# A change to a kernel

A Trainium2 kernel in raw Bass. Each change is traced through the code before it is run; then its result is given, and at the end why.

## The inputs

The reference program's inputs, by name, type and shape:

~~~text
x: float32 [64, 64, 128]
ctx_1024: float32 [64, 64, 128]
itok_BxS2_0_2047: int32 [64, 64]
mask_BxSxS2_bf1: bool [64, 64, 64]
g_xattn: float32 [4]
g_ffn: float32 [4]
L0_xattn_Wq: float32 [128, 128]
L0_xattn_bq: float32 [128]
L0_xattn_Wk: float32 [128, 128]
L0_xattn_bk: float32 [128]
L0_xattn_Wv: float32 [128, 128]
L0_xattn_bv: float32 [128]
L0_xattn_Wo: float32 [128, 128]
L0_xattn_bo: float32 [128]
L0_ffn_w_gate: int32 [384, 128]
L0_ffn_w_up: int32 [384, 128]
L0_ffn_w_down: int32 [128, 384]
L1_xattn_Wk: float32 [128, 128]
L1_xattn_bk: float32 [128]
L1_xattn_Wq: float32 [128, 128]
L1_xattn_bq: float32 [128]
L1_xattn_Wv: float32 [128, 128]
L1_xattn_bv: float32 [128]
L1_xattn_Wo: float32 [128, 128]
L1_xattn_bo: float32 [128]
L1_ffn_router_w: float32 [128, 8]
L1_ffn_router_b: float32 [8]
L1_ffn_w1: float32 [8, 128, 256]
L1_ffn_w2: float32 [8, 128, 256]
L1_ffn_w3: float32 [8, 256, 128]
L2_xattn_W_q: float32 [128, 128]
L2_xattn_b_q: float32 [128]
L2_xattn_W_k: float32 [128, 128]
L2_xattn_b_k: float32 [128]
L2_xattn_W_v: float32 [128, 128]
L2_xattn_b_v: float32 [128]
L2_xattn_W_o: float32 [128, 128]
L2_xattn_b_o: float32 [128]
L2_ffn_w_fc: float32 [512, 128]
L2_ffn_b_fc: float32 [512]
L2_ffn_w_proj: float32 [128, 512]
L2_ffn_b_proj: float32 [128]
L3_xattn_Wq: float32 [128, 128]
L3_xattn_bq: float32 [128]
L3_xattn_Wk: float32 [128, 128]
L3_xattn_bk: float32 [128]
L3_xattn_Wv: float32 [128, 128]
L3_xattn_bv: float32 [128]
L3_xattn_Wo: float32 [128, 128]
L3_xattn_bo: float32 [128]
L3_ffn_gate_w: float32 [512, 128]
L3_ffn_up_w: float32 [512, 128]
L3_ffn_down_w: float32 [128, 512]
L3_ffn_s_in: float32 [1]
L3_ffn_s_in_down: float32 [1]
~~~

## The kernel

This version passes the check below. Parts that the changes do not touch are left out, as marked.

~~~python
from contextlib import ExitStack
import concourse.bass as bass
from concourse import mybir
F32 = mybir.dt.float32
BF16 = mybir.dt.bfloat16
I32 = mybir.dt.int32
U32 = mybir.dt.uint32
U8 = mybir.dt.uint8
ALU = mybir.AluOpType
ACT = mybir.ActivationFunctionType
AX = mybir.AxisListType
P = 128
B, S, D = 64, 64, 128
T = B * S // P
NS = 2
IT = T // NS
H, HD = 16, 8
RG, HL = 4, 4
VW = HD + 1
SCALE = HD ** -0.5
MASKED = 2.0 ** 100
F0, F0C = 384, 3
E, CAP, EH = 8, 1024, 256
HALF = CAP // 2
SLOTS = E * CAP
F2 = 512
Q32, Q16 = 32, 16
XW, QW = NS * D, NS * (D + F2)
QMAX = 3 * F2
EXPONENT = 0x7F800000
WARM_UP = 16
STAGES = 8
LN_AFTER = {0: 0, 1: 1, 2: 2, 4: 3, 5: 4, 6: 5}
C_ID, C_TRI, C_ONE, C_DUP, C_CAUSAL = 0, 128, 256, 384, 512
C_PAR, C_PAIR, C_REV, C_EPS, C_HALF = 576, 578, 580, 588, 590
C_SIX = 591
C_END = 593
def flamingo(nc, x_d, ctx_d, mask_d, gx_d, gf_d, attn_d, f0_d, moe_d, f2_d, f3_d, const_d, out_d):
    def attention_order(eng, half):
        half(0, 0, 1, 0, None, None, None)
        half(1, 0, 2, 1, 0, None, None)
        half(0, 1, 2, 1, 0, 0, None)
        with eng.Fori(0, IT - 3) as j:
            half(1, j + 1, j + 3, j + 2, j + 1, j, j)
            half(0, j + 2, j + 3, j + 2, j + 1, j + 1, j)
        half(1, IT - 2, None, IT - 1, IT - 2, IT - 3, IT - 3)
        half(0, IT - 1, None, IT - 1, IT - 2, IT - 2, IT - 3)
        half(1, IT - 1, None, None, IT - 1, IT - 2, IT - 2)
        half(0, None, None, None, IT - 1, IT - 1, IT - 2)
        half(1, None, None, None, None, IT - 1, IT - 1)
        half(0, None, None, None, None, None, IT - 1)
    def ffn_order(eng, half):
        half(0, 0, None, None, None, None)
        half(1, 0, 0, None, None, None)
        half(0, 1, 0, 0, None, None)
        half(1, 1, 1, 0, 0, None)
        with eng.Fori(0, IT - 2) as j:
            half(0, j + 2, j + 1, j + 1, j, j)
            half(1, j + 2, j + 2, j + 1, j + 1, j)
        half(0, None, IT - 1, IT - 1, IT - 2, IT - 2)
        half(1, None, None, IT - 1, IT - 1, IT - 2)
        half(0, None, None, None, IT - 1, IT - 1)
        half(1, None, None, None, None, IT - 1)
    def pair_order(eng, step):
        step(0, 0, None, None, None)
        step(1, 1, None, 0, None)
        step(2, 2, 0, 1, None)
        with eng.Fori(0, IT - 3) as j:
            step(j + 3, j + 3, j + 1, j + 2, j)
        step(IT, None, IT - 2, IT - 1, IT - 3)
        step(IT + 1, None, IT - 1, None, IT - 2)
        step(IT + 2, None, None, None, IT - 1)
    with ExitStack() as stack:
        def sb(name, shape, dt=F32):
            return stack.enter_context(nc.sbuf_tensor(name, shape, dt))
        def sem(name):
            return stack.enter_context(nc.semaphore(name))
        def sems(name):
            return [sem(f"{name}{s}") for s in range(NS)]
        slots_d = [nc.dram_tensor(f"slots{k}", [SLOTS, D], F32, kind="Internal").ap() for k in range(2)]
        eo_d = nc.dram_tensor("expert_out", [SLOTS, D], F32, kind="Internal").ap()
        cst = sb("cst", [P, C_END])
        ident, tri, ones = cst[:, C_ID:C_ID + P], cst[:, C_TRI:C_TRI + P], cst[:, C_ONE:C_ONE + P]
        one_row = cst[0:1, C_ONE:C_ONE + P]
        parity = cst[:, C_PAR:C_PAR + 2]
        pair = cst[:, C_PAIR:C_PAIR + 2]
        rev = cst[:, C_REV:C_REV + E]
        eps2 = cst[:, C_EPS:C_EPS + 2]
        neg_half = cst[:, C_HALF:C_HALF + 1]
        six, twelve = cst[:, C_SIX:C_SIX + 1], cst[:, C_SIX + 1:C_SIX + 2]
        ident_b = sb("ident_b", [P, P], BF16)
        dup_b = sb("dup_b", [S, P], BF16)
# ... lines 93 to 104 left out
        amask_u8 = big[0:S, 0:1024].bitcast(U8)
        amask_f = xn_all[0:S, 0:B * S]
        amask = sb("amask", [S, B * S], BF16)
        wq, wk, wv, wo = ([sb(f"w{n}{l}", [D, D]) for l in range(4)] for n in "qkvo")
        bq, bk, bv = ([sb(f"b{n}{l}", [D, 1]) for l in range(4)] for n in "qkv")
        bo = [sb(f"bo{l}", [1, D]) for l in range(4)]
        bkp = [sb(f"bkp{l}", [D, 2]) for l in range(4)]
        y_bias = [sb(f"y_bias{l}", [1, D]) for l in range(4)]
        y_bias_b = [sb(f"y_bias_b{l}", [P, D]) for l in range(4)]
        w_raw = big[:, 1024:2176].bitcast(I32).rearrange("p (n c d) -> p n c d", n=3, c=F0C)
        w_rawf = big[:, 2176:3328].rearrange("p (n c d) -> p n c d", n=3, c=F0C)
        w0T = sb("w0T", [P, 3, F0C, P])
        tg0_127 = sb("tg0_127", [P, 1])
# ... lines 118 to 132 left out
        unscale = sb("unscale", [P, 3])
        xn = [sb(f"xn{s}", [P, D]) for s in range(NS)]
        xnT = [sb(f"xnT{s}", [D, P]) for s in range(NS)]
        bst = [sb(f"bst{s}", [P, 6]) for s in range(NS)]
        mv = [sb(f"mv{s}", [P, 2]) for s in range(NS)]
        ctxt = [sb(f"ctxt{s}", [D, 2, 2, S]) for s in range(NS)]
        kT = [sb(f"kT{s}", [D, 2, P]) for s in range(NS)]
        vbd = [sb(f"vbd{s}", [P, 2 * H * VW]) for s in range(NS)]
        qbd = [sb(f"qbd{s}", [D, P, 2]) for s in range(NS)]
        rowmax = [sb(f"rowmax{s}", [P, H]) for s in range(NS)]
        sm = [sb(f"sm{s}", [P, 2 * 512]) for s in range(NS)]
        pr = [sb(f"pr{s}", [P, 2, 512]) for s in range(NS)]
        rden = [sb(f"rden{s}", [P, H]) for s in range(NS)]
# ... lines 146 to 152 left out
        zero = hT_both[:, :, :, :].rearrange("p s c n -> p (s c n)")
        q_in = zero[:, 0:QW]
        q_r = sb("q_r", [P, QMAX])
        q_m = sb("q_m", [P, QMAX])
        bst_all = q_m[:, 0:T * 6]
        q_out = sb("q_out", [P, QW], BF16)
        q_s = sb("q_s", [P, 4, QMAX // Q16])
        gs_w = sb("gs_w", [P, QMAX // Q16])
        gscale = sb("gscale", [P, QW // Q16])
        xq = [q_out[:, s * D:(s + 1) * D] for s in range(NS)]
        hq = [q_out[:, XW + s * F2:XW + (s + 1) * F2] for s in range(NS)]
        hid_in = [q_in[:, XW + s * F2:XW + (s + 1) * F2] for s in range(NS)]
        sc_all = sb("sc_all", [P, T * E])
# ... lines 166 to 183 left out
        ps = stack.enter_context(nc.psum_tensor("ps", [P, 8, 512], F32))
        def bank(s, n):
            return ps[:, 4 * s + n, :]
        def bank_b(s, n):
            return ps[:, 4 * s + n, :].bitcast(BF16)
# ... lines 189 to 195 left out
        rstd_first = sem("rstd_first")
        wmax_ready, mask_ready = sem("wmax_ready"), sem("mask_ready")
        mv0 = sem("mv0")
        xn_ready, xnT_psum, xnT_ready, y_ready, x_done = (sems(n) for n in ("xn_ready", "xnT_psum", "xnT_ready", "y_ready", "x_done"))
        stats_ready, aggr_ready, mv_ready, rstd_ready = (sems(n) for n in ("stats_ready", "aggr_ready", "mv_ready", "rstd_ready"))
        x_biased = sems("x_biased")
        ctxt_ready, kv_psum, kv_ready, q_psum, qbd_ready = (sems(n) for n in ("ctxt_ready", "kv_psum", "kv_ready", "q_psum", "qbd_ready"))
        s_psum, rowmax_ready, sm_ready, smT_psum, p_ready = (sems(n) for n in ("s_psum", "rowmax_ready", "sm_ready", "smT_psum", "p_ready"))
        o_psum, rden_ready, o_ready, oT_psum, oT_ready = (sems(n) for n in ("o_psum", "rden_ready", "o_ready", "oT_psum", "oT_ready"))
        gu_psum, gate_ready, h0_ready = (sems(n) for n in ("gu_psum", "gate_ready", "h0_ready"))
        h_psum, hid_ready, hqT_psum, hqT_ready = (sems(n) for n in ("h_psum", "hid_ready", "hqT_psum", "hqT_ready"))
        quant_step, quotients, clip_step, clipped, q_ready = (sems(n) for n in (
            "quant_step", "quotients", "clip_step", "clipped", "q_ready"))
# ... lines 209 to 221 left out
        def _(sp):
            sp.dma_start(cst[:, :], const_d).then_inc(const_in, 16)
            sp.dma_start(xn_all[:, :].rearrange("p (t d) -> p t d", d=D),
                         ctx_d.rearrange("b s d -> (b s) d").rearrange("(t p) d -> p t d", p=P)).then_inc(ctx_in, 16)
            sp.dma_start(x_sb[:, :].rearrange("p (t d) -> p t d", d=D),
                         x_d.rearrange("b s d -> (b s) d").rearrange("(t p) d -> p t d", p=P)).then_inc(x_in, 16)
            for l in range(4):
                for dst, src in zip((wq, wk, wv, wo), attn_d[l][0:4]):
                    sp.dma_start(dst[l][:, :], src).then_inc(attn_in, 16)
                for dst, src in zip((bq, bk, bv), attn_d[l][4:7]):
                    sp.dma_start(dst[l][:, :], src.rearrange("(p a) -> p a", a=1)).then_inc(attn_in, 16)
                sp.dma_start(bo[l][:, :], attn_d[l][7].rearrange("(a n) -> a n", a=1)).then_inc(attn_in, 16)
            for n in range(2):
# ... lines 235 to 247 left out
            def load_weights(p, e):
                for n in range(2):
                    sp.dma_start(ew[p][:, n, :], moe_d[2 + n].rearrange("e d h -> d e h")[:, bass.ds(e, 1), :].rearrange("d e h -> d (e h)")
                                 ).then_inc(ew_in[p], 16)
                sp.dma_start(ew[p][:, 2, :].rearrange("p (c d) -> p c d", d=D),
                             moe_d[4].rearrange("e (c p) d -> p (e c) d", p=P)[:, bass.ds(2 * e, 2), :]).then_inc(ew_in[p], 16)
            def load_slots(s, e):
                for k in range(2):
                    sp.dma_start(ga[s][k].rearrange("p (c d) -> p c d", d=D),
                                 slots_d[k].rearrange("(n p) d -> p n d", p=P)[:, bass.ds(8 * e + 4 * s, 4), :]).then_inc(slots_in[s], 16)
            def store_eo(s, e):
                sp.wait_ge(eo_ready[s], e + 2)
                sp.dma_start(eo_d.rearrange("(n p) d -> p n d", p=P)[:, bass.ds(8 * e + 4 * s, 4), :],
                             eo_sb[:, bass.ds((2 * e + s) * HALF, HALF)].rearrange("p (c d) -> p c d", d=D)).then_inc(eo_stored[s], 16)
# ... lines 262 to 266 left out
            def expert(e, p, more_slots, more_weights):
                if more_slots:
                    for s in range(NS):
                        sp.wait_ge(gT_psum[s], e + 1)
                        load_slots(s, e + 1)
                if more_weights:
                    for s in range(NS):
                        sp.wait_ge(eo_psum[s], e + 1)
                    load_weights(p, e + 2)
                for s in range(NS):
                    store_eo(s, e)
# ... lines 278 to 290 left out
        def _(pe):
# ... lines 292 to 314 left out
            def warm_up(to):
                for _ in range(WARM_UP):
                    nc.tensor.matmul(to, ident_b[:, :], ones_b[:, :].unsqueeze(1).broadcast_to([P, 4, P]), start=True, stop=True)
            def turn_xn(k, i, s):
                pe.wait_ge(xn_ready[s], IT * k + i + 1)
                nc.tensor.transpose(bank(s, 0)[:, 0:P], xn[s][:, :], ident).then_inc(xnT_psum[s], 1)
            def attention(l):
                k = 2 * l
                def half(x, new, further, ahead, other, old, oldest):
                    y = 1 - x
                    if old is not None:
                        pe.wait_ge(p_ready[x], IT * l + old + 1)
                    if new is not None:
                        turn_xn(k, new, x)
                        pe.wait_ge(ctxt_ready[x], IT * l + new + 1)
                        nc.tensor.matmul(bank(x, 1)[:, 0:P], wk[l][:, :], ctxt[x][:, :, 0, :], start=True, stop=True)
                        for b in range(2):
                            twice = ctxt[x][:, b, :, :].rearrange("d r q -> d (r q)")
                            last = nc.tensor.matmul(bank(x, 1)[:, (1 + b) * P:(2 + b) * P], twice, wv[l][:, :], start=True, stop=True)
                        last.then_inc(kv_psum[x], 1)
                        pe.wait_ge(xnT_ready[x], IT * k + new + 1)
                        nc.tensor.matmul(bank(x, 0)[:, P:2 * P], wq[l][:, :], xnT[x][:, :], start=True, stop=True).then_inc(q_psum[x], 1)
                    if old is not None:
                        if oldest is None:
                            warm_up(bank(x, 2))
                        for b in range(2):
                            for r in range(RG):
                                heads = vbd[x][:, b * H * VW + r * 4 * VW:b * H * VW + (r + 1) * 4 * VW].rearrange("p (a h w) -> p a h w", a=2, h=2)
                                dst = bank(x, 2)[b * S:(b + 1) * S, r * 4 * VW:(r + 1) * 4 * VW].rearrange("p (a h w) -> p a h w", a=2, h=2)
                                probs = pr[x][:, b, r * P:(r + 1) * P].rearrange("p (q h) -> p h q", h=2)
                                for h2 in range(2):
                                    last = nc.tensor.matmul(dst[:, :, h2, :], probs[:, h2, :], heads[:, :, h2, :], start=True, stop=True,
                                                            skip_group_check=True)
                        last.then_inc(o_psum[x], 1)
                    if other is not None:
                        pe.wait_ge(sm_ready[y], IT * l + other + 1)
                        for b in range(2):
                            for r in range(RG):
                                c = (2 * r + b) * P
                                last = nc.tensor.transpose(bank(y, b)[:, r * P:(r + 1) * P], sm[y][:, c:c + P], ident)
                        last.then_inc(smT_psum[y], 1)
                    if old is not None:
                        pe.wait_ge(o_ready[x], IT * l + old + 1)
                        nc.tensor.transpose(bank(y, 3)[:, 0:P], o_sb[x][:, :], ident).then_inc(oT_psum[x], 1)
                    if new is not None:
                        pe.wait_ge(qbd_ready[x], IT * l + new + 1)
                        pe.wait_ge(kv_ready[x], IT * l + new + 1)
                        if oldest is not None:
                            pe.wait_ge(x_done[y], IT * k + oldest + 1)
                        for b in range(2):
                            for r in range(RG):
                                if b == 0 and l == 1:
                                    lowered = amask[:, bass.ds((new * NS + x) * 2 * S, 2 * S)].rearrange("q (b k) -> q b k", b=2).unsqueeze(2).broadcast_to([S, 2, 2, S])
                                    nc.tensor.matmul(bank(x, r)[:, 0:4 * S], dup_b[:, :], lowered, start=True, stop=False, skip_group_check=True)
                                rows = slice(32 * r, 32 * r + 32)
                                last = nc.tensor.matmul(bank(x, r)[:, 2 * b * S:(2 * b + 2) * S],
                                                        qbd[x][rows, b * S:(b + 1) * S, :].rearrange("d q h -> d (q h)"),
                                                        kT[x][rows, :, b * S:(b + 1) * S], start=(l != 1), stop=True, skip_group_check=True,
                                                        tile_position=(32 * r, 0))
                        last.then_inc(s_psum[x], 1)
                    if old is not None:
                        pe.wait_ge(oT_ready[x], IT * l + old + 1)
                        nc.tensor.matmul(bank(y, 3)[:, P:2 * P], oT[x][:, :], wo[l][:, :], start=True, stop=True).then_inc(y_ready[x], 1)
                attention_order(pe, half)
            attention(0)
            def ffn0(x, then, ahead, now, last_one, older):
# ... lines 381 to 383 left out
                if now is not None:
                    if last_one is None:
                        warm_up(bank(x, 3))
                    pe.wait_ge(xnT_ready[x], IT * 1 + now + 1)
                    for n in range(2):
                        for c in range(F0C):
# ... lines 390 to 400 left out
            def router(x, then, ahead, now, last_one, older):
                if ahead is not None:
                    turn_xn(3, ahead, 1 - x)
                if now is not None:
                    pe.wait_ge(xnT_ready[x], IT * 3 + now + 1)
                    pe.wait_ge(x_done[x], IT * 3 + now)
                    nc.tensor.matmul(bank(x, 3)[:, 0:E], xnT[x][:, :], rw[:, :], start=True, stop=False)
                    nc.tensor.matmul(bank(x, 3)[:, 0:E], one_row, rb[:, :], start=False, stop=True).then_inc(y_ready[x], 1)
# ... lines 409 to 489 left out
        def _(act):
            act.dma_start(g_sb[:, 0:4], gx_d.rearrange("(a n) -> a n", a=1).broadcast_to([P, 4])).then_inc(small_in, 16)
            act.dma_start(g_sb[:, 4:8], gf_d.rearrange("(a n) -> a n", a=1).broadcast_to([P, 4])).then_inc(small_in, 16)
            act.dma_start(rw[:, :], moe_d[0]).then_inc(small_in, 16)
            act.dma_start(rb[:, :], moe_d[1].rearrange("(a n) -> a n", a=1)).then_inc(small_in, 16)
            act.dma_start(brow[:, 0:F2], f2_d[1].rearrange("(a n) -> a n", a=1).broadcast_to([3, F2])).then_inc(small_in, 16)
            act.dma_start(brow[:, F2:F2 + D], f2_d[3].rearrange("(a n) -> a n", a=1).broadcast_to([3, D])).then_inc(small_in, 16)
            for n in range(2):
                act.dma_start(s_io[:, n:n + 1], f3_d[3 + n].rearrange("(a n) -> a n", a=1).broadcast_to([P, 1])).then_inc(small_in, 16)
            act.wait_ge(small_in, 16 * 8)
            nc.scalar.activation(tg[:, :], g_sb[:, :], ACT.Tanh).then_inc(act_prep, 1)
            for g in range(T // 4):
                act.wait_ge(ctxT_psum, g + 1)
                nc.scalar.activation(ctxT[:, 4 * g * P:4 * (g + 1) * P], ps[:, g % 2, :], ACT.Copy).then_inc(ctxT_ready, 1)
            def empty_xnT(k, i, s):
                act.wait_ge(xnT_psum[s], IT * k + i + 1)
                nc.scalar.activation(xnT[s][:, :], bank(s, 0)[:, 0:P], ACT.Copy).then_inc(xnT_ready[s], 1)
            def attention(l):
                k = 2 * l
                def half(x, new, further, ahead, other, old, oldest):
                    y = 1 - x
                    if new is not None:
                        empty_xnT(k, new, x)
                        act.wait_ge(kv_psum[x], IT * l + new + 1)
                        for a in range(2):
                            nc.scalar.activation(kT[x][:, a, :], bank(x, 1)[:, 0:P], ACT.Identity, scale=pair[:, a:a + 1], bias=bkp[l][:, a:a + 1])
                        if old is not None:
                            act.wait_ge(o_psum[x], IT * l + old + 1)
                        for a in range(2):
                            part = slice(a * S, (a + 1) * S)
                            dst = vbd[x][part, :].rearrange("p (r a h w) -> p a r h w", a=2, h=2, w=VW)[:, a, :, :, 0:HD]
                            src = bank(x, 1)[part, P:3 * P].rearrange("p (r a h w) -> p a r h w", a=2, h=2, w=HD)[:, a, :, :, :]
                            last = nc.scalar.activation(dst, src, ACT.Copy)
                        last.then_inc(kv_ready[x], 1)
                    if other is not None:
                        act.wait_ge(smT_psum[y], IT * l + other + 1)
                        nc.scalar.activation(pr[y][:, :, :], ps[:, 4 * y:4 * y + 2, :], ACT.Exp, scale=SCALE).then_inc(p_ready[y], 1)
                    if old is not None:
                        act.wait_ge(oT_psum[x], IT * l + old + 1)
                        nc.scalar.activation(oT[x][:, :], bank(y, 3)[:, 0:P], ACT.Copy).then_inc(oT_ready[x], 1)
                attention_order(act, half)
            def load_table(func):
                nc.scalar.activation(g_sb[:, 0:1], tg[:, 0:1], func)
            act.wait_ge(dve_prep, 2)
            attention(0)
            def ffn0(x, then, ahead, now, last_one, older):
                if ahead is not None:
                    empty_xnT(1, ahead, 1 - x)
                if now is not None:
                    act.wait_ge(gu_psum[x], now + 1)
                    nc.scalar.activation(gate[x][:, 0:F0], bank(x, 1)[:, 0:F0], ACT.Silu, scale=1.0 / 127.0).then_inc(gate_ready[x], 1)
# ... lines 541 to 544 left out
            def router(x, then, ahead, now, last_one, older):
                if ahead is not None:
                    empty_xnT(3, ahead, 1 - x)
# ... lines 548 to 602 left out
        def _(pool):
# ... lines 604 to 616 left out
            def lay_context(s, t):
                src = ctxT[:, bass.ds(t * P, P)].rearrange("d (b q) -> d b q", b=2).unsqueeze(2).broadcast_to([D, 2, 2, S])
                nc.gpsimd.tensor_copy(ctxt[s][:, :, :, :], src).then_inc(ctxt_ready[s], 1)
            nc.gpsimd.tensor_copy(ctxT[:, T * P:(T + NS) * P], ctxT[:, 0:NS * P]).then_inc(pool_prep, 1)
            for s in range(NS):
                lay_context(s, s)
            pool.wait_ge(pool_prep, NS + 2 * NS + 1)
            def rstd(k, i, s):
                t = i * NS + s
                pool.wait_ge(mv_ready[s], IT * LN_AFTER[k] + i + 1)
                nc.gpsimd.tensor_tensor(rstd_all[:, bass.ds(t, 1)], mv_all[:, bass.ds(2 * t + 1, 1)], neg_half, ALU.pow).then_inc(rstd_ready[s], 1)
            def take_rows(s, i):
                t = i * NS + s
                nc.gpsimd.tensor_copy(row_now[s][:, :], row_g[:, :, bass.ds(t, 1)].rearrange("p k a -> p (k a)")).then_inc(row_ready[s], 1)
            def gather(s):
                for k in range(2):
                    nc.gpsimd.indirect_dma_start(
                        got[s][:, k, :], None, eo_d, bass.IndirectOffsetOnAxis(ap=row_now[s][:, k:k + 1].bitcast(U32), axis=0),
                        bounds_check=SLOTS - 1, oob_is_err=False).then_inc(got_in[s], 16)
            def mixed_rstd(s, i):
                pool.wait_ge(mixed[s], i + 1)
                t = i * NS + s
                nc.gpsimd.tensor_tensor(rstd_all[:, bass.ds(t, 1)], mv_all[:, bass.ds(2 * t + 1, 1)], neg_half, ALU.pow).then_inc(rstd_moe[s], 1)
            def attention(l):
                def half(x, new, further, ahead, other, old, oldest):
                    if l == 2 and further is not None:
                        take_rows(1 - x, further)
                        pool.wait_ge(row_ready[1 - x], further + 1)
                    if new is not None:
                        xt = x_sb[:, bass.ds((new * NS + x) * D, D)]
                        pool.wait_ge(xn_ready[x], IT * 2 * l + new + 1)
                        nc.gpsimd.tensor_tensor(xt, xt, y_bias_b[l][:, :], ALU.add).then_inc(x_biased[x], 1)
                        if l == 2 and further is not None:
                            gather(1 - x)
                        pool.wait_ge(kv_psum[x], IT * l + new + 1)
                        lay_context(x, new * NS + NS + x)
                    if l == 2 and further is not None:
                        mixed_rstd(1 - x, further)
                    if oldest is not None:
                        rstd(2 * l, oldest, 1 - x)
                def half_without_rstd(x, new, further, ahead, other, old, oldest):
                    half(x, new, further, ahead, other, old, None)
                attention_order(pool, half if 2 * l in LN_AFTER else half_without_rstd)
            pool.wait_ge(dve_prep, 2)
            attention(0)
            def after_ffn(k):
                def half(x, then, ahead, now, last_one, older):
                    if older is not None:
                        rstd(k, older, x)
                return half
            pool.wait_ge(mask_in, 16)
            causal = cst[0:S, C_CAUSAL:C_CAUSAL + S].unsqueeze(1).broadcast_to([S, B, S])
            mask3 = amask_f.rearrange("q (b k) -> q b k", k=S)
            nc.gpsimd.tensor_copy(amask_f, amask_u8[:, :]).then_inc(mask_ready, 1)
            pool.wait_ge(mask_ready, 1)
            nc.gpsimd.tensor_tensor(mask3, mask3, causal, ALU.mult).then_inc(mask_ready, 1)
            pool.wait_ge(mask_ready, 2)
            nc.gpsimd.tensor_scalar(amask[:, :], amask_f, -1.0, MASKED, ALU.add, ALU.mult).then_inc(mask_ready, 1)
            pool.wait_ge(mask_ready, 3)
            pool.wait_ge(wmax_ready, 1)
            nc.gpsimd.partition_all_reduce(w_amax[:, :], w_max[:, :], P, bass.bass_isa.ReduceOp.max).then_inc(wamax_ready, 1)
            pool.wait_ge(wamax_ready, 1)
            ffn_order(pool, after_ffn(1))
            attention(1)
# ... lines 681 to 705 left out
            def after_pair(c, x, h, px, ph):
                if ph is not None:
                    for s in range(NS):
                        rstd(5, ph, s)
# ... lines 710 to 712 left out
        def _(dve):
            v = nc.vector
            prep = [0]
            def then(ins):
                prep[0] += 1
                ins.then_inc(prep_step, 1)
                dve.wait_ge(prep_step, prep[0])
# ... lines 720 to 726 left out
            STEP = 8
# ... lines 728 to 736 left out
            def counted(sem, base):
                count = [0]
                def link(ins):
                    count[0] += 1
                    ins.then_inc(sem, 1)
                    dve.wait_ge(sem, base + count[0])
                return link
            def blocks(a, width):
                return a.rearrange("p (n w) -> p n w", w=width)
            def over(a, width):
                return a.unsqueeze(2).broadcast_to([P, a.shape[1], width])
            BLOCK_STEPS, BLOCK_WEIGHT_STEPS = 3, 4
            def block_exponents(src, c, link):
                link(v.tensor_reduce(c, blocks(src, Q32), AX.X, ALU.max, apply_absolute_value=True))
                link(v.tensor_scalar(c.bitcast(I32), c.bitcast(I32), EXPONENT, None, ALU.bitwise_and))
                link(v.tensor_scalar(c, c, 2.0 ** -126, None, ALU.max))
            def block_lift(src, r, c):
                return v.scalar_tensor_tensor(blocks(r, Q32), over(c, Q32), 1.5 * 2.0 ** 20, blocks(src, Q32), ALU.mult, ALU.add)
            def block_lower(r, dst, c):
                return v.scalar_tensor_tensor(blocks(dst, Q32), over(c, Q32), -1.5 * 2.0 ** 20, blocks(r, Q32), ALU.mult, ALU.add)
            FP4_STEPS, FP4_WEIGHT_STEPS = 14, 16
            def fp4_scales(nb, gs, link):
                sc, c, sc8, inv = (q_s[:, n, nb] for n in range(4))
                link(v.scalar_tensor_tensor(sc, sc, 1.0 / 6.0, gs, ALU.mult, ALU.mult))
                link(v.tensor_scalar(sc, sc, 448.0, None, ALU.min))
                link(v.tensor_scalar(c.bitcast(I32), sc.bitcast(I32), EXPONENT, None, ALU.bitwise_and))
                link(v.tensor_scalar(c, c, 2.0 ** -6, None, ALU.max))
                link(v.scalar_tensor_tensor(sc, c, 1.5 * 2.0 ** 20, sc, ALU.mult, ALU.add))
                link(v.scalar_tensor_tensor(sc8, c, -1.5 * 2.0 ** 20, sc, ALU.mult, ALU.add))
                link(v.tensor_scalar(inv, sc8, 2.0 ** -9, None, ALU.max))
                link(v.reciprocal(inv, inv))
                link(v.scalar_tensor_tensor(inv, inv, 1.0 + 2.0 ** -22, gs, ALU.mult, ALU.mult))
            def fp4_quotients(src, r, m, inv, link):
                link(v.tensor_tensor(blocks(r, Q16), blocks(src, Q16), over(inv, Q16), ALU.mult))
                link(v.tensor_scalar(m.bitcast(I32), r.bitcast(I32), EXPONENT, None, ALU.bitwise_and))
                link(v.tensor_scalar(m, m, 1.0, None, ALU.max))
                link(v.scalar_tensor_tensor(r, m, 1.5 * 2.0 ** 22, r, ALU.mult, ALU.add))
            def fp4_round(r, m):
                return v.scalar_tensor_tensor(r, m, -1.5 * 2.0 ** 22, r, ALU.mult, ALU.add)
# ... lines 776 to 789 left out
            def norm(k, i, s, to=None):
                t = i * NS + s
                if k == 0:
                    dve.wait_ge(rstd_first, 1)
                elif k == 4:
                    dve.wait_ge(rstd_moe[s], i + 1)
                else:
                    dve.wait_ge(rstd_ready[s], IT * LN_AFTER[k - 1] + i + 1)
                mean, rs = mv_all[:, bass.ds(2 * t, 1)], rstd_all[:, bass.ds(t, 1)]
                v.tensor_scalar(xn[s][:, :] if to is None else to, x_sb[:, bass.ds(t * D, D)], mean, rs, ALU.subtract, ALU.mult).then_inc(xn_ready[s], 1)
                if k == 3:
                    v.tensor_scalar(xn_all[:, bass.ds(t * D, D)], x_sb[:, bass.ds(t * D, D)], mean, rs, ALU.subtract, ALU.mult).then_inc(xn_kept, 1)
            def residual(k, i, s, gain, through):
                t = i * NS + s
                xt = x_sb[:, bass.ds(t * D, D)]
                dve.wait_ge(y_ready[s], IT * k + i + 1)
                v.scalar_tensor_tensor(xt, bank(through, 3)[:, P:2 * P], gain, xt, ALU.mult, ALU.add).then_inc(x_done[s], 1)
            def statistics(k, i, s):
                if k not in LN_AFTER:
                    return
                t = i * NS + s
                n = IT * LN_AFTER[k] + i + 1
                dve.drain()
                v.bn_stats(bst[s][:, :], x_sb[:, bass.ds(t * D, D)]).then_inc(stats_ready[s], 1)
                dve.drain()
                v.bn_aggr(mv[s][:, :], bst[s][:, :]).then_inc(aggr_ready[s], 1)
                dve.wait_ge(aggr_ready[s], n)
                v.tensor_tensor(mv_all[:, bass.ds(2 * t, 2)], mv[s][:, :], eps2, ALU.add).then_inc(mv_ready[s], 1)
            def mix(s, i):
# ... lines 819 to 830 left out
                dve.wait_ge(mix_aggr[s], i + 1)
                v.tensor_tensor(mv_all[:, bass.ds(2 * t, 2)], mv[s][:, :], eps2, ALU.add).then_inc(mixed[s], 1)
            def attention(l):
                k = 2 * l
                def half(x, new, further, ahead, other, old, oldest):
                    y = 1 - x
                    if new is not None:
                        dve.wait_ge(q_psum[x], IT * l + new + 1)
                        v.scalar_tensor_tensor(qbd[x][:, :, :], bank(x, 0)[:, P:2 * P].unsqueeze(2).broadcast_to([D, P, 2]), bq[l][:, :],
                                               parity.unsqueeze(1).broadcast_to([D, P, 2]), ALU.add, ALU.mult).then_inc(qbd_ready[x], 1)
                    if old is not None:
                        n = IT * l + old + 1
                        dve.wait_ge(o_psum[x], n)
                        o3 = bank(x, 2)[:, 0:H * VW].rearrange("p (h w) -> p h w", w=VW)
                        v.reciprocal(rden[x][:, :], o3[:, :, HD]).then_inc(rden_ready[x], 1)
                        dve.wait_ge(rden_ready[x], n)
                        v.tensor_tensor(o_sb[x][:, :].rearrange("p (h w) -> p h w", w=HD), o3[:, :, 0:HD],
                                        rden[x][:, :].unsqueeze(2).broadcast_to([P, H, HD]), ALU.mult).then_inc(o_ready[x], 1)
                    if oldest is not None:
                        dve.wait_ge(x_biased[y], IT * l + oldest + 1)
                        residual(k, oldest, y, tg[:, l:l + 1], x)
                        statistics(k, oldest, y)
                    if ahead is not None:
                        norm(k, ahead, y)
                    if l == 2 and further is not None:
                        mix(y, further)
                    if new is not None:
                        n = IT * l + new + 1
                        dve.wait_ge(s_psum[x], n)
                        sc = ps[:, 4 * x:4 * x + 4, 0:4 * S].rearrange("p r (g k) -> p r g k", k=S)
                        v.tensor_reduce(rowmax[x][:, :].rearrange("p (r g) -> p r g", r=RG), sc, AX.X, ALU.max).then_inc(rowmax_ready[x], 1)
                        dve.wait_ge(rowmax_ready[x], n)
                        v.tensor_tensor(sm[x][:, :].rearrange("p (r g k) -> p r g k", r=RG, k=S), sc,
                                        rowmax[x][:, :].rearrange("p (r g) -> p r g", r=RG).unsqueeze(3).broadcast_to([P, RG, 4, S]),
                                        ALU.subtract).then_inc(sm_ready[x], 1)
                norm(k, 0, 0)
                attention_order(dve, half)
            attention(0)
            def ffn0(x, then, ahead, now, last_one, older):
                y = 1 - x
                if last_one is not None:
# ... lines 872 to 881 left out
            dve.wait_ge(blk_in, 16 * 5)
            v.tensor_reduce(w_max[:, :], w_blk[:, 2:5, :], AX.X, ALU.max, apply_absolute_value=True).then_inc(wmax_ready, 1)
            ffn_order(dve, ffn0)
            attention(1)
            def router(x, then, ahead, now, last_one, older):
                y = 1 - x
                if last_one is not None:
                    dve.wait_ge(y_ready[y], IT * 3 + last_one + 1)
                    v.tensor_copy(sc_all[:, bass.ds((last_one * NS + y) * E, E)], bank(y, 3)[:, 0:E]).then_inc(x_done[y], 1)
                if then is not None:
                    if now is not None:
                        dve.wait_ge(xnT_psum[x], IT * 3 + now + 1)
                    norm(3, then, x)
# ... lines 895 to 898 left out
            def link(ins):
                steps[0] += 1
                ins.then_inc(route_step, 1)
                dve.wait_ge(route_step, steps[0])
            def te(a):
                return a.rearrange("p (t e) -> p t e", e=E)
            def over_e(a):
                return a.unsqueeze(2).broadcast_to([P, T, E])
# ... lines 907 to 1026 left out
            def ffn3(c, x, h, px, ph):
# ... lines 1028 to 1042 left out
                if px is not None or ph is not None:
                    before = slice(0 if px is not None else XW, QW if ph is not None else XW)
                    dve.wait_ge(clipped[1], c)
                    v.scalar_tensor_tensor(blocks(q_out[:, before], Q16), blocks(q_r[:, before], Q16), 6.0,
                                           over(q_s[:, 2, before.start // Q16:before.stop // Q16], Q16), ALU.subtract, ALU.mult).then_inc(q_ready[1], 1)
                if quantises:
                    fp4_scales(nb, gscale[:, nb], link)
                    fp4_quotients(q_in[:, span], q_r[:, span], q_m[:, span], q_s[:, 3, nb], link)
                    fp4_round(q_r[:, span], q_m[:, span]).then_inc(quotients[1], 1)
                if ph is not None:
                    for s in range(NS):
                        residual(7, ph, s, unscale[:, 2:3], s)
            pair_order(dve, ffn3)
_ATTN = [[f"L{l}_xattn_{n}" for n in (
# ... lines 1057 to 1059 left out
_MOE = ["L1_ffn_router_w", "L1_ffn_router_b", "L1_ffn_w1", "L1_ffn_w2", "L1_ffn_w3"]
_F2 = ["L2_ffn_w_fc", "L2_ffn_b_fc", "L2_ffn_w_proj", "L2_ffn_b_proj"]
_F3 = ["L3_ffn_gate_w", "L3_ffn_up_w", "L3_ffn_down_w", "L3_ffn_s_in", "L3_ffn_s_in_down"]
_OUT = (64, 64, 128)
def _constants():
# ... lines 1065 to 1067 left out
    c[:, C_ID:C_ID + P] = np.eye(P)
    c[:, C_TRI:C_TRI + P] = p[:, None] <= p[None, :]
    c[:, C_ONE:C_ONE + P] = 1.0
    c[:, C_DUP:C_DUP + P] = p[:, None] == p[None, :] // 2
    c[:, C_CAUSAL:C_CAUSAL + S] = p[:S][None, :] <= p[:, None]
    c[:, C_PAR:C_PAR + 2] = (p[:, None] // HD) % 2 == np.arange(2)[None, :]
    c[:, C_PAIR:C_PAIR + 2] = (p[:, None] // (2 * HD)) % 2 == np.arange(2)[None, :]
    c[:, C_REV:C_REV + E] = E - np.arange(E)
    c[:, C_EPS + 1] = 1e-5
    c[:, C_HALF] = -0.5
    c[:, C_SIX:C_SIX + 2] = 6.0, 12.0
    return c
def kernel(**inputs):
# ... lines 1081 to 1085 left out
    def give(name, a):
        a = np.ascontiguousarray(a)
        if a.dtype == np.bool_:
            a = a.view(np.uint8)
        arrays[f"in_{name}"] = a
        return nc.dram_tensor(f"in_{name}", a.shape, mybir.dt.from_np(a.dtype), kind="ExternalInput").ap()
    def group(names):
        return [give(n, inputs[n]) for n in names]
# ... lines 1094 to 1097 left out
    out = nc.dram_tensor("out", _OUT, F32, kind="ExternalOutput").ap()
# ... lines 1099 to 1102 left out
~~~

## The check

Each version is built for the chip and then run in the instruction-level simulator with its race detector on. The run must end, and the outputs must be finite and agree with the reference within bounds. A version can fail by a data race, a semaphore race, a deadlock, NaN or inf, wrong values, a read of memory that it has not written, or a refusal by the build. The simulator fills memory that was never written with NaN and refuses most reads of bytes that still belong to an earlier tile.

## Change 1, to the kernel above

~~~diff
--- before.py
+++ after.py
@@ -15,7 +15,7 @@
 NS = 2
 IT = T // NS
 H, HD = 16, 8
-RG, HL = 4, 4
+RG, NP = 4, 8
 VW = HD + 1
 SCALE = HD ** -0.5
 MASKED = 2.0 ** 100
@@ -32,9 +32,9 @@
 STAGES = 8
 LN_AFTER = {0: 0, 1: 1, 2: 2, 4: 3, 5: 4, 6: 5}
 C_ID, C_TRI, C_ONE, C_DUP, C_CAUSAL = 0, 128, 256, 384, 512
-C_PAR, C_PAIR, C_REV, C_EPS, C_HALF = 576, 578, 580, 588, 590
+C_PAR, C_PAIR, C_REV, C_EPS, C_HALF = 576, 593, 580, 588, 590
 C_SIX = 591
-C_END = 593
+C_END = 601
 def flamingo(nc, x_d, ctx_d, mask_d, gx_d, gf_d, attn_d, f0_d, moe_d, f2_d, f3_d, const_d, out_d):
     def attention_order(eng, half):
         half(0, 0, 1, 0, None, None, None)
@@ -83,7 +83,7 @@
         ident, tri, ones = cst[:, C_ID:C_ID + P], cst[:, C_TRI:C_TRI + P], cst[:, C_ONE:C_ONE + P]
         one_row = cst[0:1, C_ONE:C_ONE + P]
         parity = cst[:, C_PAR:C_PAR + 2]
-        pair = cst[:, C_PAIR:C_PAIR + 2]
+        pair = cst[:, C_PAIR:C_PAIR + NP]
         rev = cst[:, C_REV:C_REV + E]
         eps2 = cst[:, C_EPS:C_EPS + 2]
         neg_half = cst[:, C_HALF:C_HALF + 1]
@@ -108,7 +108,7 @@
         wq, wk, wv, wo = ([sb(f"w{n}{l}", [D, D]) for l in range(4)] for n in "qkvo")
         bq, bk, bv = ([sb(f"b{n}{l}", [D, 1]) for l in range(4)] for n in "qkv")
         bo = [sb(f"bo{l}", [1, D]) for l in range(4)]
-        bkp = [sb(f"bkp{l}", [D, 2]) for l in range(4)]
+        bkp = [sb(f"bkp{l}", [D, NP]) for l in range(4)]
         y_bias = [sb(f"y_bias{l}", [1, D]) for l in range(4)]
         y_bias_b = [sb(f"y_bias_b{l}", [P, D]) for l in range(4)]
         w_raw = big[:, 1024:2176].bitcast(I32).rearrange("p (n c d) -> p n c d", n=3, c=F0C)
@@ -136,7 +136,6 @@
         bst = [sb(f"bst{s}", [P, 6]) for s in range(NS)]
         mv = [sb(f"mv{s}", [P, 2]) for s in range(NS)]
         ctxt = [sb(f"ctxt{s}", [D, 2, 2, S]) for s in range(NS)]
-        kT = [sb(f"kT{s}", [D, 2, P]) for s in range(NS)]
         vbd = [sb(f"vbd{s}", [P, 2 * H * VW]) for s in range(NS)]
         qbd = [sb(f"qbd{s}", [D, P, 2]) for s in range(NS)]
         rowmax = [sb(f"rowmax{s}", [P, H]) for s in range(NS)]
@@ -156,6 +155,7 @@
         q_m = sb("q_m", [P, QMAX])
         bst_all = q_m[:, 0:T * 6]
         q_out = sb("q_out", [P, QW], BF16)
+        kT = [a[:, 0:NP * P].rearrange("d (p k) -> d p k", p=NP) for a in (q_r, q_m)]
         q_s = sb("q_s", [P, 4, QMAX // Q16])
         gs_w = sb("gs_w", [P, QMAX // Q16])
         gscale = sb("gscale", [P, QW // Q16])
@@ -199,7 +199,7 @@
         xn_ready, xnT_psum, xnT_ready, y_ready, x_done = (sems(n) for n in ("xn_ready", "xnT_psum", "xnT_ready", "y_ready", "x_done"))
         stats_ready, aggr_ready, mv_ready, rstd_ready = (sems(n) for n in ("stats_ready", "aggr_ready", "mv_ready", "rstd_ready"))
         x_biased = sems("x_biased")
-        ctxt_ready, kv_psum, kv_ready, q_psum, qbd_ready = (sems(n) for n in ("ctxt_ready", "kv_psum", "kv_ready", "q_psum", "qbd_ready"))
+        ctxt_ready, k_psum, v_psum, kv_ready, q_psum, qbd_ready = (sems(n) for n in ("ctxt_ready", "k_psum", "v_psum", "kv_ready", "q_psum", "qbd_ready"))
         s_psum, rowmax_ready, sm_ready, smT_psum, p_ready = (sems(n) for n in ("s_psum", "rowmax_ready", "sm_ready", "smT_psum", "p_ready"))
         o_psum, rden_ready, o_ready, oT_psum, oT_ready = (sems(n) for n in ("o_psum", "rden_ready", "o_ready", "oT_psum", "oT_ready"))
         gu_psum, gate_ready, h0_ready = (sems(n) for n in ("gu_psum", "gate_ready", "h0_ready"))
@@ -327,13 +327,7 @@
                     if new is not None:
                         turn_xn(k, new, x)
                         pe.wait_ge(ctxt_ready[x], IT * l + new + 1)
-                        nc.tensor.matmul(bank(x, 1)[:, 0:P], wk[l][:, :], ctxt[x][:, :, 0, :], start=True, stop=True)
-                        for b in range(2):
-                            twice = ctxt[x][:, b, :, :].rearrange("d r q -> d (r q)")
-                            last = nc.tensor.matmul(bank(x, 1)[:, (1 + b) * P:(2 + b) * P], twice, wv[l][:, :], start=True, stop=True)
-                        last.then_inc(kv_psum[x], 1)
-                        pe.wait_ge(xnT_ready[x], IT * k + new + 1)
-                        nc.tensor.matmul(bank(x, 0)[:, P:2 * P], wq[l][:, :], xnT[x][:, :], start=True, stop=True).then_inc(q_psum[x], 1)
+                        nc.tensor.matmul(bank(x, 1)[:, 0:P], wk[l][:, :], ctxt[x][:, :, 0, :], start=True, stop=True).then_inc(k_psum[x], 1)
                     if old is not None:
                         if oldest is None:
                             warm_up(bank(x, 2))
@@ -346,11 +340,18 @@
                                     last = nc.tensor.matmul(dst[:, :, h2, :], probs[:, h2, :], heads[:, :, h2, :], start=True, stop=True,
                                                             skip_group_check=True)
                         last.then_inc(o_psum[x], 1)
+                    if new is not None:
+                        pe.wait_ge(xnT_ready[x], IT * k + new + 1)
+                        nc.tensor.matmul(bank(x, 0)[:, P:2 * P], wq[l][:, :], xnT[x][:, :], start=True, stop=True).then_inc(q_psum[x], 1)
+                        for b in range(2):
+                            twice = ctxt[x][:, b, :, :].rearrange("d r q -> d (r q)")
+                            last = nc.tensor.matmul(bank(x, 0)[:, (2 + b) * P:(3 + b) * P], twice, wv[l][:, :], start=True, stop=True)
+                        last.then_inc(v_psum[x], 1)
                     if other is not None:
                         pe.wait_ge(sm_ready[y], IT * l + other + 1)
                         for b in range(2):
                             for r in range(RG):
-                                c = (2 * r + b) * P
+                                c = b * 512 + r * P
                                 last = nc.tensor.transpose(bank(y, b)[:, r * P:(r + 1) * P], sm[y][:, c:c + P], ident)
                         last.then_inc(smT_psum[y], 1)
                     if old is not None:
@@ -362,15 +363,11 @@
                         if oldest is not None:
                             pe.wait_ge(x_done[y], IT * k + oldest + 1)
                         for b in range(2):
-                            for r in range(RG):
-                                if b == 0 and l == 1:
-                                    lowered = amask[:, bass.ds((new * NS + x) * 2 * S, 2 * S)].rearrange("q (b k) -> q b k", b=2).unsqueeze(2).broadcast_to([S, 2, 2, S])
-                                    nc.tensor.matmul(bank(x, r)[:, 0:4 * S], dup_b[:, :], lowered, start=True, stop=False, skip_group_check=True)
-                                rows = slice(32 * r, 32 * r + 32)
-                                last = nc.tensor.matmul(bank(x, r)[:, 2 * b * S:(2 * b + 2) * S],
-                                                        qbd[x][rows, b * S:(b + 1) * S, :].rearrange("d q h -> d (q h)"),
-                                                        kT[x][rows, :, b * S:(b + 1) * S], start=(l != 1), stop=True, skip_group_check=True,
-                                                        tile_position=(32 * r, 0))
+                            if l == 1:
+                                lowered = amask[:, bass.ds(((new * NS + x) * 2 + b) * S, S)].unsqueeze(1).broadcast_to([S, NP, S])
+                                nc.tensor.matmul(bank(x, 2 + b), dup_b[:, :], lowered, start=True, stop=False)
+                            last = nc.tensor.matmul(bank(x, 2 + b), qbd[x][:, b * S:(b + 1) * S, :].rearrange("d q h -> d (q h)"),
+                                                    kT[x][:, :, b * S:(b + 1) * S], start=(l != 1), stop=True)
                         last.then_inc(s_psum[x], 1)
                     if old is not None:
                         pe.wait_ge(oT_ready[x], IT * l + old + 1)
@@ -510,15 +507,17 @@
                     y = 1 - x
                     if new is not None:
                         empty_xnT(k, new, x)
-                        act.wait_ge(kv_psum[x], IT * l + new + 1)
-                        for a in range(2):
+                        act.wait_ge(k_psum[x], IT * l + new + 1)
+                        for a in range(NP):
                             nc.scalar.activation(kT[x][:, a, :], bank(x, 1)[:, 0:P], ACT.Identity, scale=pair[:, a:a + 1], bias=bkp[l][:, a:a + 1])
                         if old is not None:
                             act.wait_ge(o_psum[x], IT * l + old + 1)
+                        act.wait_ge(qbd_ready[x], IT * l + new + 1)
+                        act.wait_ge(v_psum[x], IT * l + new + 1)
                         for a in range(2):
                             part = slice(a * S, (a + 1) * S)
                             dst = vbd[x][part, :].rearrange("p (r a h w) -> p a r h w", a=2, h=2, w=VW)[:, a, :, :, 0:HD]
-                            src = bank(x, 1)[part, P:3 * P].rearrange("p (r a h w) -> p a r h w", a=2, h=2, w=HD)[:, a, :, :, :]
+                            src = bank(x, 0)[part, 2 * P:4 * P].rearrange("p (r a h w) -> p a r h w", a=2, h=2, w=HD)[:, a, :, :, :]
                             last = nc.scalar.activation(dst, src, ACT.Copy)
                         last.then_inc(kv_ready[x], 1)
                     if other is not None:
@@ -648,7 +647,7 @@
                         nc.gpsimd.tensor_tensor(xt, xt, y_bias_b[l][:, :], ALU.add).then_inc(x_biased[x], 1)
                         if l == 2 and further is not None:
                             gather(1 - x)
-                        pool.wait_ge(kv_psum[x], IT * l + new + 1)
+                        pool.wait_ge(v_psum[x], IT * l + new + 1)
                         lay_context(x, new * NS + NS + x)
                     if l == 2 and further is not None:
                         mixed_rstd(1 - x, further)
@@ -857,12 +856,11 @@
                     if new is not None:
                         n = IT * l + new + 1
                         dve.wait_ge(s_psum[x], n)
-                        sc = ps[:, 4 * x:4 * x + 4, 0:4 * S].rearrange("p r (g k) -> p r g k", k=S)
-                        v.tensor_reduce(rowmax[x][:, :].rearrange("p (r g) -> p r g", r=RG), sc, AX.X, ALU.max).then_inc(rowmax_ready[x], 1)
+                        sc = ps[:, 4 * x + 2:4 * x + 4, :].rearrange("p b (g k) -> p (b g) k", k=S)
+                        v.tensor_reduce(rowmax[x][:, :], sc, AX.X, ALU.max).then_inc(rowmax_ready[x], 1)
                         dve.wait_ge(rowmax_ready[x], n)
-                        v.tensor_tensor(sm[x][:, :].rearrange("p (r g k) -> p r g k", r=RG, k=S), sc,
-                                        rowmax[x][:, :].rearrange("p (r g) -> p r g", r=RG).unsqueeze(3).broadcast_to([P, RG, 4, S]),
-                                        ALU.subtract).then_inc(sm_ready[x], 1)
+                        v.tensor_tensor(sm[x][:, :].rearrange("p (g k) -> p g k", k=S), sc,
+                                        rowmax[x][:, :].unsqueeze(2).broadcast_to([P, 2 * NP, S]), ALU.subtract).then_inc(sm_ready[x], 1)
                 norm(k, 0, 0)
                 attention_order(dve, half)
             attention(0)
@@ -1071,7 +1069,7 @@
     c[:, C_DUP:C_DUP + P] = p[:, None] == p[None, :] // 2
     c[:, C_CAUSAL:C_CAUSAL + S] = p[:S][None, :] <= p[:, None]
     c[:, C_PAR:C_PAR + 2] = (p[:, None] // HD) % 2 == np.arange(2)[None, :]
-    c[:, C_PAIR:C_PAIR + 2] = (p[:, None] // (2 * HD)) % 2 == np.arange(2)[None, :]
+    c[:, C_PAIR:C_PAIR + NP] = p[:, None] // (2 * HD) == np.arange(NP)[None, :]
     c[:, C_REV:C_REV + E] = E - np.arange(E)
     c[:, C_EPS + 1] = 1e-5
     c[:, C_HALF] = -0.5
~~~

### Trace

1. Hunks in order.
- Constants: `HL` goes, `NP = 8` comes; `C_PAIR` moves to 593 with 8 columns; `C_END` is 601.
- `pair` and `bkp` widen to 8 columns.
- `kT` stops being its own tensor and becomes views of `q_r` (s=0) and `q_m` (s=1), columns 0:1024.
- `kv_psum` splits into `k_psum` and `v_psum`.
- PE: K stays in `bank(x,1)[:,0:P]`; q follows the o matmuls; V moves to `bank(x,0)[:,2P:4P]`; scores move to banks 2 and 3 of x; the transposes read `b*512 + r*P`.
- ACT: eight kT activations, an added wait on `qbd_ready`, and V read from bank 0.
- Pool: `lay_context` waits on `v_psum`.
- DVE: `sc` covers banks 4x+2 and 4x+3.
- `_constants`: eight pair columns.

2. Constants. 593+8 = 601 = `C_END`, and columns 591:593 stay with `six` and `twelve`. `p // 16 == arange(8)` marks dims 16a..16a+15, which is pair a. The lines filling `bkp` are left out. Another use of `HL` would be in omitted lines; none is printed.

3. Score arithmetic. The stationary operand `qbd[x][:, b*S:(b+1)*S, :]` is [128, 128] (q,h). The moving operand is [128, 8, 64], 512 columns, one fp32 bank. Pair a of kT is zero outside its 16 dims, and parity chooses the head, so output column 64a+k is q·k for head 2a+h. `sm` becomes b*512 + 64a + k. The transpose at `b*512 + r*P` takes pairs 2r and 2r+1, giving partitions (a k) and columns (q h) at r*P of `bank(y,b)`. Before, `(2r+b)*P` fetched the same two pairs, so `pr` keeps its layout and `heads` matches. `rowmax` has 16 entries for 16 groups. Values close correctly.

4. Mask at l=1. `lowered` is [64, 8, 64] at (2*new+x)*2+b, previously the same block pair at 2S. The first matmul has start=True over the whole bank, and the second has start=False over the same 512 columns. One group per bank: closed.

5. kT aliasing. 1024 ≤ `QMAX` 1536. `bst_all` is `q_m[:,0:192]`. Can ACT overwrite it early? kT[1] is written after `k_psum[1]`, which follows `xn_ready[1]`, from a norm that waits for `rstd_first`; its producer is in lines left out, though it stands for the first statistics. Other uses of `q_r` and `q_m` before `ffn3` are also in omitted lines and are not judged. Within attention, ACT's rewrite of kT[x] for i+1 follows `k_psum[x]`, incremented by a matmul after the scores of i; the Trainium skill ("TensorE: Matmul & The Clock Gate") says matmuls start and complete in program order. Closed there.

6. Semaphore cycle? For half(0,0,...): PE needs `xnT_ready`, issues q and then V; DVE needs `q_psum` and gives `qbd_ready`; ACT needs `k_psum`, `qbd_ready` and `v_psum`, then gives `kv_ready`; PE needs that before scores. In half(1,j+1,...), old=j: o is issued before q and V, ACT's `o_psum` wait is met, and DVE does qbd before its o work. At j=0, l=0 the counts are `k_psum[1]` ≥ 2, `qbd_ready[1]` ≥ 2 and `v_psum[1]` ≥ 2, each one increment per new tile. The tail halves with new=None skip all of them on every engine. No cycle.

7. Bank reuse for the scores. Before writing `bank(x,2)`, PE has waited `o_ready[x]`, so DVE's read of o is over. For `bank(x,3)`, `x_done[y]` covers the residual and the previous half's `oT_ready` covers the transposed o. The smT transposes write `bank(y,0)` and `bank(y,1)`; PE waited `kv_ready[y]` in the preceding half, and that increment comes after ACT's K and V reads. K into `bank(x,1)` follows `p_ready[x]`. All closed by waits.

8. Context. `lay_context` rewrites `ctxt[x]` after `v_psum[x]`, which is on the second V matmul, later than K in PE order. Closed.

9. Bank 0 of x inside one half. Four parties use it: the xn transpose in 0:P, q in P:2P, V in 2P:4P, and the readers. The transpose against ACT's copy is closed by `xnT_psum`, and that copy against the q and V writes by `xnT_ready`. ACT's V read against DVE's q read is closed by the new `act.wait_ge(qbd_ready[x], ...)`. What holds PE's V writes away from DVE's q read? PE issues `nc.tensor.matmul(bank(x, 0)[:, P:2 * P], ...).then_inc(q_psum[x], 1)` and then, with no wait, two `nc.tensor.matmul(bank(x, 0)[:, (2 + b) * P:(3 + b) * P], ...)`. DVE does `dve.wait_ge(q_psum[x], ...)` and reads `bank(x, 0)[:, P:2 * P]` on all 128 partitions. PE's next wait on that read is `pe.wait_ge(qbd_ready[x], ...)`, well after V.

10. Run for half(0,0,...), l=0: other and old are None. DVE has issued norm(0,0,0) and sits on `q_psum[0]` ≥ 1. When q completes the count is 1; DVE starts reading bank 0 columns 128:256 while PE streams V into columns 256:384, then 384:512, of the same bank. The bytes are disjoint but the bank and quadrants are shared. The Trainium skill ("PSUM — Partial Sum Buffer") says a TensorE write and a VectorE access in one bank and quadrant at once collide even at disjoint columns, and that guarding must be by bank. In a middle trip, half(1,j+1,...) repeats this in bank 4.

11. Did the earlier code have this overlap? There q in bank 0 was followed by o in bank 2, transposes in the y banks, and then scores behind `qbd_ready`; V sat in bank 1, with one increment after both K and V. The move of V opens the window, since `q_psum` fires before the V writes.

12. K in `bank(x,1)`: ACT reads it after `k_psum`, and PE's next write to that bank is smT in the next half, after `kv_ready`. Closed.

13. Weighing. Values, counts and buffer lifetimes close in the printed lines. The one open pair is PE's V writes against DVE's qbd read in bank (x,0), unordered in every half with a new tile, from the first half of attention(0). Nothing faulty is met earlier in printed code. The doubt is whether disjoint columns in one bank are reported; the check's race class includes bank conflicts. A data race is forecast.

Verdict before the run: it fails with a data race (chance of passing: 22 in 100).

### Result

The version failed with a data race.

~~~text
PsumBankConflict: PSUM bank conflict (core 0): DVE READ(ps) and the earlier PE WRITE(ps) both use PSUM bank 0, partitions 0-31, and nothing orders them: the earlier instruction is PE instruction #54 and engine DVE is only synchronized with PE instructions through #52.
Prior Instruction I-372 :  PE Matmult out=[dt.float32@ps_set+384:[[4096, 128], [1, 128]]] in=[dt.float32@wv0_set:[[128, 128], [1, 128]], dt.float32@ctxt0_set+128:[[256, 128], [1, 128]]] start_tensor_calc=True stop_tensor_calc=True tile_size=(128, 128) tile_position=(0, 0)  update:S[v_psum0]++1
Current Instruction I-4699 : DVE TensorScalarPtr wait:S[q_psum0]>=1 out=[dt.float32@qbd0_set:[[256, 128], [1, 256]]] in=[dt.float32@ps_set+128:[[4096, 128], [1, 128], [0, 2]], dt.float32@bq0_set:[[1, 128], [1, 1]], dt.float32@cst_set+576:[[601, 128], [0, 128], [1, 2]]] op0=AluOpType.add reverse0=False op1=AluOpType.mult reverse1=False apply_transpose=False is_tensor_scalar_addr=False is_scalar_tensor_tensor=True is_tensor_tensor_scan=False negate_second_output=False  update:S[qbd_ready0]++1
~~~

## Trying a fix

Steps 9 to 11 found this fault. PE #54, on `ps` column 384 and `v_psum0`, is the second V matmul; `q_psum0`>=1 syncs DVE only through #52, the q matmul. Bank 0 must be fully written before `q_psum`, so V goes first, still behind `xnT_ready`.

~~~diff
--- before.py
+++ after.py
@@ -343,9 +343,9 @@
                     if new is not None:
                         pe.wait_ge(xnT_ready[x], IT * k + new + 1)
-                        nc.tensor.matmul(bank(x, 0)[:, P:2 * P], wq[l][:, :], xnT[x][:, :], start=True, stop=True).then_inc(q_psum[x], 1)
                         for b in range(2):
                             twice = ctxt[x][:, b, :, :].rearrange("d r q -> d (r q)")
                             last = nc.tensor.matmul(bank(x, 0)[:, (2 + b) * P:(3 + b) * P], twice, wv[l][:, :], start=True, stop=True)
                         last.then_inc(v_psum[x], 1)
+                        nc.tensor.matmul(bank(x, 0)[:, P:2 * P], wq[l][:, :], xnT[x][:, :], start=True, stop=True).then_inc(q_psum[x], 1)
                     if other is not None:
                         pe.wait_ge(sm_ready[y], IT * l + other + 1)
~~~

With q last, `q_psum` covers every PE write to bank (x,0) of the half. `xnT_ready` keeps V behind ACT's copy, and `qbd_ready` keeps ACT's V read behind DVE's. Each semaphore still gets one increment per tile, and `v_psum` still follows K, so the context is safe. The remaining risk is a second fault that this one hid: uses of `q_r` and `q_m` in left-out lines, where `kT` now lies. Passing is more likely than not. Chance of passing: 74 in 100.

The patched version passed the check.

The run confirms that no reported conflict remains, and that the `kT` views of `q_r` and `q_m` pass the check; the patched version was not run on a chip. The patch cures the fault by issue order alone and keeps the change. It gives up the overlap of DVE's q read with PE's V writes, which the bank rule forbids anyway. ACT's `v_psum` wait stays, though `qbd_ready` now implies it. A `qbd_ready[x]` wait on PE between q and V would also order the pair.

## Why change 1 failed

The deciding rule is in the Trainium skill, "PSUM — Partial Sum Buffer": accesses by two engines are guarded by bank and quadrant, so disjoint columns do not help. Before the change V lay in bank 1 of x, and PE wrote nothing more to bank 0 of x between q and its `qbd_ready` wait. By that page, accesses that overlap on a chip raise an error and can give VectorE wrong data.

The trace in hindsight. The forecast was right. Step 9 decided it by asking what holds PE's V writes away from DVE's q read, and step 10 carried it through the first half. Step 11 rightly names what protected the passing kernel. Step 5 left other uses of `q_r` and `q_m` open, and step 2 the filling of `bkp`, both resting on left-out lines. The patched version keeps those edits and passes, which settles both doubts for the check. The message settles the doubt in step 13 about disjoint columns.

To carry over. When a matmul output moves into a PSUM bank that already holds another result, check that the increment releasing a reader on another engine sits on the last matmul into that bank and quadrant or on a later one, or that a wait on the reader precedes the later writes.
